# A change to a kernel

A Trainium2 kernel in raw Bass. Each change is traced through the code before it is run; then its result is given, and at the end why.

## The inputs

From the reference program:

~~~python
kernel_name = 'mk_flamingo_gated_d4_seqx_r4_ca3a4e'
~~~

The reference program's inputs, by name, type and shape:

~~~text
x: float32 [2, 1024, 256]
ctx_512: float32 [2, 64, 128]
g_xattn: float32 [4]
g_ffn: float32 [4]
L0_xattn_Wq: float32 [256, 1024]
L0_xattn_Wk: float32 [128, 1024]
L0_xattn_Wv: float32 [128, 1024]
L0_xattn_Wo: float32 [1024, 256]
L0_xattn_bo: float32 [256]
L0_ffn_Wr: float32 [256, 8]
L0_ffn_W1: float32 [8, 256, 1024]
L0_ffn_W2: float32 [8, 1024, 256]
L1_xattn_Wq: float32 [256, 256]
L1_xattn_bq: float32 [256]
L1_xattn_Wk: float32 [128, 256]
L1_xattn_bk: float32 [256]
L1_xattn_Wv: float32 [128, 256]
L1_xattn_bv: float32 [256]
L1_ffn_base_W: float32 [256, 256]
L1_ffn_base_b: float32 [256]
L1_ffn_disc_mu: float32 [8, 256]
L1_ffn_disc_sigma: float32 [8, 256]
L1_ffn_down_W: float32 [8, 256, 64]
L1_ffn_down_b: float32 [8, 64]
L1_ffn_up_W: float32 [8, 64, 256]
L1_ffn_up_b: float32 [8, 256]
L1_ffn_conv_W: float32 [8, 256, 256]
L1_ffn_conv_b: float32 [8, 256]
L2_xattn_Wq: float32 [256, 256]
L2_xattn_Wkv: float32 [512, 128]
L2_xattn_Wo: float32 [256, 256]
L2_ffn_U1: float32 [256, 64]
L2_ffn_V1: float32 [64, 1024]
L2_ffn_b1: float32 [1024]
L2_ffn_U2: float32 [1024, 64]
L2_ffn_V2: float32 [64, 256]
L2_ffn_b2: float32 [256]
L3_xattn_ln1_g: float32 [256]
L3_xattn_ln1_b: float32 [256]
L3_xattn_ln2_g: float32 [256]
L3_xattn_ln2_b: float32 [256]
L3_xattn_a1_wq: float32 [16, 256, 32]
L3_xattn_a1_wk: float32 [16, 256, 32]
L3_xattn_a1_wv: float32 [16, 256, 32]
L3_xattn_a1_li1_w: float32 [512, 256]
L3_xattn_a1_li1_b: float32 [256]
L3_xattn_a1_lnx_g: float32 [256]
L3_xattn_a1_lnx_b: float32 [256]
L3_xattn_a1_lny_g: float32 [256]
L3_xattn_a1_lny_b: float32 [256]
L3_xattn_a1_ln3_g: float32 [256]
L3_xattn_a1_ln3_b: float32 [256]
L3_xattn_a1_li2_w: float32 [256, 1024]
L3_xattn_a1_li2_b: float32 [1024]
L3_xattn_a1_li3_w: float32 [1024, 256]
L3_xattn_a1_li3_b: float32 [256]
L3_xattn_a2_wq: float32 [16, 256, 32]
L3_xattn_a2_wk: float32 [16, 128, 32]
L3_xattn_a2_wv: float32 [16, 128, 32]
L3_xattn_a2_li1_w: float32 [512, 256]
L3_xattn_a2_li1_b: float32 [256]
L3_xattn_a2_lnx_g: float32 [256]
L3_xattn_a2_lnx_b: float32 [256]
L3_xattn_a2_lny_g: float32 [128]
L3_xattn_a2_lny_b: float32 [128]
L3_xattn_a2_ln3_g: float32 [256]
L3_xattn_a2_ln3_b: float32 [256]
L3_xattn_a2_li2_w: float32 [256, 1024]
L3_xattn_a2_li2_b: float32 [1024]
L3_xattn_a2_li3_w: float32 [1024, 256]
L3_xattn_a2_li3_b: float32 [256]
L3_ffn_ln_gamma: float32 [256]
L3_ffn_ln_beta: float32 [256]
L3_ffn_router_w: float32 [256, 8]
L3_ffn_gate_up_w: float32 [8, 256, 2048]
L3_ffn_down_w: float32 [8, 1024, 256]
L3_ffn_shared_gate_up_w: float32 [256, 512]
L3_ffn_shared_down_w: float32 [256, 256]
~~~

## The kernel

This version passes the check below. Parts that the changes do not touch are left out, as marked.

~~~python
from contextlib import ExitStack
import concourse.bass as bass
from concourse import mybir
F32 = mybir.dt.float32
I32 = mybir.dt.int32
BF16 = mybir.dt.bfloat16
ALU = mybir.AluOpType
ACT = mybir.ActivationFunctionType
AX_X = mybir.AxisListType.X
P = 128
D = 256
DC = D // P
B = 2
T = 2048
TILES = T // P
PAIRS = TILES // 2
TOK = T // B
KEYS = 64
# ... lines 19 to 30 left out
    def sem(name):
        taken.append(nc.alloc_semaphore(f"{stage}_{name}"))
        return taken[-1]
# ... lines 34 to 38 left out
    def sb(name, shape, dtype=F32):
        return ctx.enter_context(nc.sbuf_tensor(name, shape, dtype))
# ... lines 41 to 51 left out
        "ps": ctx.enter_context(nc.psum_tensor("banks", [P, 8, 512], F32)),
    }
def plan_weights(core, area, name, make):
    used = 0
    def carve(shape):
# ... lines 57 to 60 left out
        part = core["areas"][area][0:shape[0], used:used + size]
# ... lines 62 to 95 left out
def layer_norm(core, ctx, sem, name, twice=False):
    nc, ps = core["nc"], core["ps"]
    def sb(part, shape):
        return ctx.enter_context(nc.sbuf_tensor(f"{name}_{part}", shape, F32))
# ... lines 100 to 134 left out
    def turn(pe, j, src, bank=7):
# ... lines 136 to 143 left out
    def store(act, j, dsts, bank=7):
# ... lines 145 to 156 left out
def opening(core, a, ctx, sem):
    nc, ps = core["nc"], core["ps"]
    def sb(name, shape):
        return ctx.enter_context(nc.sbuf_tensor(f"open_{name}", shape, F32))
# ... lines 161 to 191 left out
    def gpsimd(pool):
        nc.gpsimd.memset(core["ident"][:, :], 0.0).then_inc(ident_zero, 1)
        pool.wait_ge(ident_zero, 1)
        nc.gpsimd.affine_select(out=core["ident"][:, :], in_=core["ident"][:, :], compare_op=ALU.not_equal,
                                fill=1.0, base=0, pattern=[[-1, P]], channel_multiplier=1).then_inc(ident_made, 1)
# ... lines 197 to 236 left out
def stage_attention(core, a, name, width, scale, plan, following, source, out_tile, gate, bias,
                    norm_out, context, opens=False):
    nc, ps = core["nc"], core["ps"]
    HEADS = 16
    HK = HEADS * KEYS
# ... lines 242 to 248 left out
    with ExitStack() as ctx:
        def sb(part, shape):
            return ctx.enter_context(nc.sbuf_tensor(f"{name}_{part}", shape, F32))
        _, weights_in, weights_total, (finish, bias_row, gb) = plan
        wq_t, wo, turns, wk, wv = finish(sb)
        sem, clear_semaphores = named_semaphores(nc, name)
        w_turned, w_stored = sem("w_turned"), sem("w_stored")
# ... lines 256 to 261 left out
        out_ready, out_added = sem("out_ready"), sem("out_added")
        if narrow:
            ctx_twice_made, values_ready, values_made = sem("ctx_twice_made"), sem("values_ready"), sem("values_made")
            heads_ready, heads_stored = sem("heads_ready"), sem("heads_stored")
# ... lines 266 to 271 left out
        if narrow:
            ctx_twice = sb("ctx_twice", [P, B, 2, KEYS])
            half = sb("half", [P, 2])
            v_blk = sb("v_blk", [P, B, HEADS, width])
            heads = sb("heads", [P, 2, chunks, P])
# ... lines 277 to 281 left out
        pt = sb("pt", [P, 2, HK])
# ... lines 283 to 294 left out
        before = opening(core, a, ctx, sem) if opens else {}
        with nc.Block() as block:
# ... lines 297 to 303 left out
            def _(pool):
# ... lines 305 to 308 left out
                nc.gpsimd.affine_select(out=mask[:, :], in_=mask[:, :], compare_op=ALU.is_ge, fill=0.0, base=0,
                                        pattern=[[-width, per]], channel_multiplier=1).then_inc(mask_set, 1)
                pool.wait_ge(mask_set, 2)
                nc.gpsimd.affine_select(out=mask[:, :], in_=mask[:, :], compare_op=ALU.is_ge, fill=0.0,
                                        base=width - 1, pattern=[[width, per]],
                                        channel_multiplier=-1).then_inc(mask_made, 1)
                if narrow:
# ... lines 316 to 318 left out
                    nc.gpsimd.affine_select(out=half[:, 0:1], in_=half[:, 0:1], compare_op=ALU.is_ge, fill=0.0,
                                            base=KEYS - 1, pattern=[[0, 1]], channel_multiplier=-1).then_inc(mask_made, 1)
                    nc.gpsimd.affine_select(out=half[:, 1:2], in_=half[:, 1:2], compare_op=ALU.is_ge, fill=0.0,
                                            base=-KEYS, pattern=[[0, 1]], channel_multiplier=1).then_inc(mask_made, 1)
# ... lines 323 to 334 left out
            def _(pe):
# ... lines 336 to 363 left out
                if narrow:
# ... lines 365 to 368 left out
                    pe.wait_ge(values_made, B)
                for i in range(TILES + TURN):
# ... lines 371 to 390 left out
                    if narrow and HEADS_OUT <= i < TILES + HEADS_OUT:
# ... lines 392 to 403 left out
                        last.then_inc(heads_ready, 1)
# ... lines 405 to 429 left out
            def _(act):
                if opens:
                    before["scalar"](act)
                for n, (srcs, dst) in enumerate(turns):
                    act.wait_ge(w_turned, n + 1)
                    nc.scalar.activation(dst, ps[:, n % 2, 0:P * len(srcs)], ACT.Copy).then_inc(w_stored, 1)
# ... lines 436 to 445 left out
                for i in range(TILES + TURN):
# ... lines 447 to 449 left out
                    if 2 <= i <= TILES + 1:
                        k = i - 2
                        act.wait_ge(probs_turned, k + 1)
                        if k >= 2:
                            act.wait_ge(heads_ready if narrow else out_ready, k - 1)
                        nc.scalar.activation(pt[:, k % 2, :], ps[:, 4:6, :].rearrange("p a n -> p (a n)"),
                                             ACT.Copy).then_inc(probs_stored, 1)
                    if narrow and HEADS_OUT <= i < TILES + HEADS_OUT:
                        k = i - HEADS_OUT
                        act.wait_ge(heads_ready, k + 1)
                        if k >= 2:
                            act.wait_ge(out_ready, k - 1)
                        copy_bank(nc, heads[:, k % 2].rearrange("p c n -> p (c n)"), ps[:, 7, 0:HEADS * width]).then_inc(heads_stored, 1)
# ... lines 463 to 465 left out
            def _(dve):
# ... lines 467 to 473 left out
                if narrow:
                    nc.vector.tensor_copy(ctx_twice[:, :, :, :], context[:, :].rearrange("p (b k) -> p b k", b=B)
                                          .unsqueeze(2).to_broadcast([P, B, 2, KEYS])).then_inc(ctx_twice_made, 1)
# ... lines 477 to 488 left out
                if narrow:
                    dve.wait_ge(mask_made, 4)
                    for b in range(B):
                        dve.wait_ge(values_ready, b + 1)
                        nc.vector.tensor_tensor(
# ... lines 494 to 496 left out
                            ALU.mult).then_inc(values_made, 1)
# ... lines 498 to 545 left out
def layout_l0(a):
    def layout(carve):
# ... lines 548 to 551 left out
        def finish(sb):
            wq_t = sb("wq_t", [P, 8, D])
# ... lines 554 to 558 left out
def copy_bank(nc, dst, bank_ap):
    return nc.scalar.activation(dst, bank_ap, ACT.Copy)
# ... lines 561 to 573 left out
def stage_top1(core, a, plan, following):
    nc, ps = core["nc"], core["ps"]
# ... lines 576 to 586 left out
    with ExitStack() as ctx:
        def sb(part, shape, dtype=F32):
            return ctx.enter_context(nc.sbuf_tensor(f"{name}_{part}", shape, dtype))
        sem, clear_semaphores = named_semaphores(nc, name)
        made, xn_sent, x_sent, shares_made = sem("made"), sem("xn_sent"), sem("x_sent"), sem("shares_made")
# ... lines 592 to 594 left out
        spread, mapped, places_made = sem("spread"), sem("mapped"), sem("places_made")
# ... lines 596 to 599 left out
        out_ready, y_stored, added = sem("out_ready"), sem("y_stored"), sem("added")
# ... lines 601 to 619 left out
        with nc.Block() as block:
# ... lines 621 to 649 left out
            def _(pool):
                nc.gpsimd.memset(tri[:, :], 1.0).then_inc(made, 1)
                nc.gpsimd.memset(ones[:, :], 1.0).then_inc(made, 1)
                for table, pattern, base, up in ((iota_e, [[1, E]], 0, 0), (iota_lo, [[1, P]], 0, 0),
                                                 (iota_hi, [[1, BLOCKS]], 0, 0),
                                                 (first_token, [[P, TILES]], -NONE, 0), (in_tile, [[0, 1]], 0, 1)):
                    nc.gpsimd.iota(table[:, :], pattern, base=base, channel_multiplier=up,
                                   allow_small_or_imprecise_dtypes=True).then_inc(made, 1)
                pool.wait_ge(made, 7)
                nc.gpsimd.affine_select(out=tri[:, :], in_=tri[:, :], compare_op=ALU.is_gt, fill=0.0, base=0,
                                        pattern=[[1, P]], channel_multiplier=-1).then_inc(made, 1)
                nc.gpsimd.memset(xr[:, :, :, :], 0.0).then_inc(made, 1)
                pool.wait_ge(made, 9)
# ... lines 663 to 681 left out
            def _(pe):
# ... lines 683 to 693 left out
                pe.wait_ge(made, 8)
# ... lines 695 to 701 left out
                for n in range(TILES):
                    if n % (TILES // 2) == 0:
                        pe.wait_ge(spread, n // (TILES // 2) + 1)
# ... lines 705 to 753 left out
            def _(act):
                act.wait_ge(weights_in, weights_total)
                for g in range(T // 512):
                    act.wait_ge(raw_ready, g + 1)
                    copy_bank(nc, raw[:, g * 512:(g + 1) * 512], ps[0:E, g, :]).then_inc(raw_stored, 1)
                act.wait_ge(shifted, 1)
                nc.scalar.activation(pr[:, :, :], pr[:, :, :], ACT.Exp).then_inc(exped, 1)
                act.wait_ge(made, 8)
                act.wait_ge(found, 1)
                nc.scalar.activation(spot[:, :, 1, :], hit[:, :, :], ACT.Copy, scale=in_tile[:, 0:1]).then_inc(in_row, 1)
                def store_rows(t):
# ... lines 765 to 767 left out
                    copy_bank(nc, xrt[:, t % 2].rearrange("p c n -> p (c n)"), ps[:, 7, :]).then_inc(rows_stored, 1)
# ... lines 769 to 787 left out
            def _(dve):
# ... lines 789 to 805 left out
                dve.wait_ge(made, 8)
# ... lines 807 to 838 left out
                for n in range(0, TILES, TILES // 2):
                    tt(low_hot[:, n:n + TILES // 2, :], iota_lo[:, :].unsqueeze(1).to_broadcast([P, TILES // 2, P]),
                       rank[:, n:n + TILES // 2].unsqueeze(2).to_broadcast([P, TILES // 2, P]), ALU.is_equal).then_inc(spread, 1)
# ... lines 842 to 858 left out
def stage_top2(core, a, plan):
    nc, ps = core["nc"], core["ps"]
    name, full, half = "l3f", TOP2_FULL, TOP2_HALF
# ... lines 862 to 880 left out
    with ExitStack() as ctx:
        def sb(part, shape, dtype=F32):
            return ctx.enter_context(nc.sbuf_tensor(f"{name}_{part}", shape, dtype))
        sem, clear_semaphores = named_semaphores(nc, name)
        made, xn_sent, shares_made = sem("made"), sem("xn_sent"), sem("shares_made")
# ... lines 886 to 888 left out
        found, in_row, spread, mapped, places_made = sem("found"), sem("in_row"), sem("spread"), sem("mapped"), sem("places_made")
# ... lines 890 to 896 left out
        out_ready, weighed, y_stored, added = sem("out_ready"), sem("weighed"), sem("y_stored"), sem("added")
# ... lines 898 to 937 left out
        with nc.Block() as block:
# ... lines 939 to 968 left out
            def _(pool):
                nc.gpsimd.memset(tri[:, :], 1.0).then_inc(made, 1)
                nc.gpsimd.memset(ones[:, :], 1.0).then_inc(made, 1)
                nc.gpsimd.memset(xr[:, :, :, :], 0.0).then_inc(made, 1)
                nc.gpsimd.memset(up_to[:, :, :], 1.0).then_inc(made, 1)
                for table, pattern, base, up in ((iota_e, [[1, E]], 0, 0), (iota_t, [[1, max(full, half)]], 0, 0),
                                                 (iota_lo, [[1, P]], 0, 0), (iota_hi, [[1, BLOCKS]], 0, 0),
                                                 (first_token, [[P, TILES]], -NONE, 0), (in_tile, [[0, 1]], 0, 1)):
                    nc.gpsimd.iota(table[:, :], pattern, base=base, channel_multiplier=up,
                                   allow_small_or_imprecise_dtypes=True).then_inc(made, 1)
                pool.wait_ge(made, 10)
                nc.gpsimd.affine_select(out=tri[:, :], in_=tri[:, :], compare_op=ALU.is_gt, fill=0.0, base=0,
                                        pattern=[[1, P]], channel_multiplier=-1).then_inc(made, 1)
                nc.gpsimd.affine_select(out=up_to[:, :, :], in_=up_to[:, :, :], compare_op=ALU.is_gt, fill=0.0, base=1,
                                        pattern=[[1, E], [-1, E]], channel_multiplier=0).then_inc(made, 1)
# ... lines 984 to 1021 left out
            def _(pe):
# ... lines 1023 to 1054 left out
                def count():
                    pe.wait_ge(made, 12)
# ... lines 1057 to 1068 left out
                for n in range(2 * TILES):
                    if n % (TILES // 2) == 0:
                        pe.wait_ge(spread, n // (TILES // 2) + 1)
# ... lines 1072 to 1125 left out
            def _(act):
                act.wait_ge(weights_in, weights_total)
                for g in range(T // 512):
                    act.wait_ge(raw_ready, g + 1)
                    copy_bank(nc, raw[:, g * 512:(g + 1) * 512], ps[0:E, g, :]).then_inc(raw_stored, 1)
                act.wait_ge(shifted, 1)
                nc.scalar.activation(pr[:, :, :], pr[:, :, :], ACT.Exp).then_inc(exped, 1)
                def shared_copy(n):
                    act.wait_ge(s_hid_ready, n + 1)
                    copy_bank(nc, su(n), ps[:, n % 4, :]).then_inc(s_copied, 1)
# ... lines 1136 to 1169 left out
                act.wait_ge(made, 12)
# ... lines 1171 to 1187 left out
            def _(dve):
# ... lines 1189 to 1205 left out
                dve.wait_ge(made, 9)
# ... lines 1207 to 1323 left out
                for n in range(0, 2 * TILES, TILES // 2):
                    tt(low_hot[:, n:n + TILES // 2, :], iota_lo[:, :].unsqueeze(1).to_broadcast([P, TILES // 2, P]),
                       flat(slot)[:, n:n + TILES // 2].unsqueeze(2).to_broadcast([P, TILES // 2, P]), ALU.is_equal).then_inc(spread, 1)
# ... lines 1327 to 1367 left out
def one_head_weights(a):
    def make(carve):
        wq, wq_t = carve([P, DC, D]), carve([P, DC, D])
# ... lines 1371 to 1377 left out
def stage_one_head(core, a, plan, following):
    nc, ps = core["nc"], core["ps"]
    gate = core["gate_attn"][:, 1:2]
    BK = B * KEYS
    with ExitStack() as ctx:
        _, weights_in, weights_total, (wq, wq_t, wk, wv, bq, bk, bv) = plan
        def sb(part, shape):
            return ctx.enter_context(nc.sbuf_tensor(f"l1a_{part}", shape, F32))
        sem, clear_semaphores = named_semaphores(nc, "l1a")
        zeroed, w_ready, w_stored = sem("zeroed"), sem("w_ready"), sem("w_stored")
        kv_ready, kv_stored, fold_ready, fold_stored = sem("kv_ready"), sem("kv_stored"), sem("fold_ready"), sem("fold_stored")
        values_made = sem("values_made")
        scores_ready, centred, exped = sem("scores_ready"), sem("centred"), sem("exped")
        probs_ready, probs_turned, probs_stored = sem("probs_ready"), sem("probs_turned"), sem("probs_stored")
        out_ready, out_added = sem("out_ready"), sem("out_added")
# ... lines 1393 to 1399 left out
        pt = sb("pt", [P, 2, PAIR])
# ... lines 1401 to 1403 left out
        with nc.Block() as block:
# ... lines 1405 to 1413 left out
            def _(pe):
# ... lines 1415 to 1424 left out
                pe.wait_ge(w_stored, 1)
                pe.wait_ge(kv_stored, 1)
                pe.wait_ge(values_made, 1)
# ... lines 1428 to 1436 left out
                for j in range(PAIRS + 4):
# ... lines 1438 to 1460 left out
                    if 2 <= j <= PAIRS + 1:
# ... lines 1462 to 1465 left out
                        for u in range(2):
                            last = nc.tensor.matmul(ps[:, 5 + k % 2, u * D:(u + 1) * D], pt[:, k % 2, u * P:(u + 1) * P],
# ... lines 1468 to 1470 left out
            def _(act):
                act.wait_ge(w_ready, 1)
                copy_bank(nc, wq_t[:, :, :].rearrange("p c d -> p (c d)"), ps[:, 0, :]).then_inc(w_stored, 1)
# ... lines 1474 to 1479 left out
                copy_bank(nc, fold_q[:, :, :].rearrange("p c k -> p (c k)"), ps[:, 3, 0:DC * BK]).then_inc(fold_stored, 1)
                copy_bank(nc, score_bias[:, :], ps[:, 4, 0:BK]).then_inc(fold_stored, 1)
                for j in range(PAIRS + 4):
# ... lines 1483 to 1485 left out
                    if 1 <= j <= PAIRS:
# ... lines 1487 to 1490 left out
                        copy_bank(nc, pt[:, k % 2, :], ps[:, 4, 0:PAIR]).then_inc(probs_stored, 1)
# ... lines 1492 to 1494 left out
            def _(dve):
# ... lines 1496 to 1498 left out
                nc.vector.tensor_tensor(values[:, :], ps[:, 2, 0:D], bv[:, :], ALU.add).then_inc(values_made, 1)
                dve.wait_ge(fold_stored, 2)
                dve.wait_ge(zeroed, 1)
                for j in range(PAIRS + 4):
                    if 3 <= j <= PAIRS + 2:
                        norm_normalise(dve, j - 3, tiles_of(core["x"]), tiles_of(core["xn"]))
                    if 1 <= j <= PAIRS:
# ... lines 1506 to 1509 left out
                        nc.vector.reciprocal(sm[:, k % 2, :], sm[:, k % 2, :])
                        dve.drain()
                        nc.vector.tensor_tensor(own(k), own(k), sm[:, k % 2, :].unsqueeze(2).to_broadcast([P, 2, KEYS]),
                                                ALU.mult).then_inc(probs_ready, 1)
                    if j < PAIRS:
# ... lines 1515 to 1518 left out
                        nc.vector.tensor_tensor(
                            own(j), ps[:, j % 2, 0:2 * KEYS].rearrange("p (u k) -> p u k", u=2),
                            score_bias[:, b * KEYS:(b + 1) * KEYS].unsqueeze(1).to_broadcast([P, 2, KEYS]), ALU.add)
# ... lines 1522 to 1524 left out
                        nc.vector.tensor_tensor(own(j), own(j), mx[:, j % 2, :].unsqueeze(2).to_broadcast([P, 2, KEYS]),
# ... lines 1526 to 1535 left out
def adapter_weights(a):
    R = 64
    def make(carve):
        base = carve([P, DC, D])
# ... lines 1540 to 1542 left out
        loads = [(base[:, :, :], a["L1_ffn_base_W"].rearrange("(c p) d -> p c d", p=P)),
# ... lines 1544 to 1546 left out
        return loads, (base, base_row, mu, sigma, down_b, up_b, conv_b)
    return make
def stage_adapter(core, a, plan, following, beside):
    nc, ps = core["nc"], core["ps"]
    gate = core["gate_ffn"][:, 1:2]
    R = 64
    with ExitStack() as ctx:
        _, weights_in, weights_total, (base, base_row, mu, sigma, down_b, up_b, conv_b) = plan
        def sb(part, shape, dtype=F32):
            return ctx.enter_context(nc.sbuf_tensor(f"l1f_{part}", shape, dtype))
        sem, clear_semaphores = named_semaphores(nc, "l1f")
        made = sem("made")
# ... lines 1559 to 1563 left out
        hid_ready, hid_stored, out_ready, out_added = sem("hid_ready"), sem("hid_stored"), sem("out_ready"), sem("out_added")
# ... lines 1565 to 1571 left out
        wide = sb("wide", [P, 3, DC, B, P])
# ... lines 1573 to 1590 left out
        def turned(dst_part, src, ident_rows, cols):
            return lambda bank: nc.tensor.transpose(ps[0:cols, bank, dst_part:dst_part + ident_rows], src,
                                                    core["ident"][0:ident_rows, 0:ident_rows])
        def product(rows_n, c0, cols, parts):
            def go(bank):
                for n, (lhs, rhs) in enumerate(parts):
                    last = nc.tensor.matmul(ps[0:rows_n, bank, c0:c0 + cols], lhs, rhs, start=(n == 0),
# ... lines 1598 to 1600 left out
        steps = [([turned(dc * D + oc * P, base[:, oc, dc * P:(dc + 1) * P], P, P) for dc in range(DC) for oc in range(DC)],
# ... lines 1602 to 1617 left out
        with nc.Block() as block:
# ... lines 1619 to 1622 left out
            def _(pool):
                nc.gpsimd.memset(down[:, :, :, :], 0.0).then_inc(made, 1)
                nc.gpsimd.memset(up_t[:, :, :, :], 0.0).then_inc(made, 1)
                nc.gpsimd.memset(wide[:, 2], 1.0).then_inc(made, 1)
                nc.gpsimd.memset(down_col[:, :], 0.0).then_inc(made, 1)
                nc.gpsimd.iota(iota_e[:, :], [[1, E]], base=0, channel_multiplier=0,
                               allow_small_or_imprecise_dtypes=True).then_inc(made, 1)
                nc.gpsimd.iota(iota_p[:, :], [[0, 1]], base=0, channel_multiplier=1,
                               allow_small_or_imprecise_dtypes=True).then_inc(made, 1)
                beside["gpsimd"](pool)
                pool.wait_ge(made, 6)
# ... lines 1634 to 1655 left out
            def _(pe):
# ... lines 1657 to 1663 left out
                for b in range(B):
                    for n in range(3 * DC):
                        k, dc = n // DC, n % DC
                        last = nc.tensor.matmul(ps[:, 3, b * E:(b + 1) * E], wide[:, k, dc, b, :], inv_t[:, k, dc, :],
# ... lines 1668 to 1686 left out
                pe.wait_ge(beside["values_made"], 1)
# ... lines 1688 to 1714 left out
            def _(act):
# ... lines 1716 to 1722 left out
                copy_bank(nc, inv_t[:, :, :, :].rearrange("p k c e -> p (k c e)"), ps[:, 2, 0:3 * DC * E]).then_inc(means_wide, 1)
                act.wait_ge(hot_turned, 1)
                copy_bank(nc, hot_t[:, :, :].rearrange("e b n -> e (b n)"), ps[0:E, 2, 0:B * P]).then_inc(hot_stored, 1)
                act.wait_ge(made, 6)
                for n, (_, rows_n, cols, dst) in enumerate(steps):
# ... lines 1728 to 1730 left out
                    if dst is None:
                        last = nc.scalar.activation(
                            down_col[0:R, :], ps[0:R, n % 2, 0:B * P].rearrange("p (b n) -> p b n", b=B)[:, :, 0], ACT.Copy)
                    else:
                        last = copy_bank(nc, dst, ps[0:rows_n, n % 2, 0:cols])
# ... lines 1736 to 1746 left out
            def _(dve):
# ... lines 1748 to 1751 left out
                nc.vector.reciprocal(inv[:, 0, :], sigma[:, :])
# ... lines 1753 to 1762 left out
                dve.wait_ge(made, 6)
                for k in range(2):
                    last = ts(wide[:, k], sums[:, 1 - k].unsqueeze(3).to_broadcast([P, DC, B, P]), 1.0 / TOK, None, ALU.mult)
# ... lines 1766 to 1815 left out
def prepare_narrow(core, ctx, plan):
    nc, ps = core["nc"], core["ps"]
    context = core["ctx_t"]
    _, weights_in, weights_total, (wq, wkv, wo) = plan
    def sb(part, shape):
# ... lines 1821 to 1839 stand in the diff
        nc.gpsimd.affine_select(out=half[:, 0:1], in_=half[:, 0:1], compare_op=ALU.is_ge, fill=0.0,
                                base=KEYS - 1, pattern=[[0, 1]], channel_multiplier=-1).then_inc(half_made, 1)
        nc.gpsimd.affine_select(out=half[:, 1:2], in_=half[:, 1:2], compare_op=ALU.is_ge, fill=0.0,
                                base=-KEYS, pattern=[[0, 1]], channel_multiplier=1).then_inc(half_made, 1)
# ... lines 1844 to 1849 stand in the diff
            for q, src in enumerate(srcs):
                last = nc.tensor.transpose(ps[:, 4 + n, q * P:(q + 1) * P], src, core["ident"][:, :])
            last.then_inc(w_turned, 1)
        pe.wait_ge(w_stored, 1)
        for c in range(DC):
# ... lines 1855 to 1858 left out
        pe.wait_ge(w_stored, 2)
        for b in range(B):
            nc.tensor.matmul(ps[:, 4 + b, 0:D], ctx_twice[:, b].rearrange("p a k -> p (a k)"), wkv_t[:, 1, :],
                             start=True, stop=True).then_inc(values_ready, 1)
    def scalar(act):
        for n, (_, dst) in enumerate(turns):
            act.wait_ge(w_turned, n + 1)
            copy_bank(nc, dst[:, :, :].rearrange("p c n -> p (c n)"), ps[:, 4 + n, :]).then_inc(w_stored, 1)
# ... lines 1867 to 1876 stand in the diff
            for b in range(B):
                last = nc.vector.tensor_tensor(
                    k_blk[:, c, b, :].rearrange("p (e k) -> p e k", e=2),
                    ps[:, 7, c * P + b * KEYS:c * P + (b + 1) * KEYS].unsqueeze(1).to_broadcast([P, 2, KEYS]),
                    odd_even[:, :].unsqueeze(2).to_broadcast([P, 2, KEYS]), ALU.mult)
        last.then_inc(keys_made, 1)
        for b in range(B):
            dve.wait_ge(values_ready, b + 1)
            last = nc.vector.tensor_tensor(
                v_blk[:, b].rearrange("p (m e d) -> p m e d", e=2, d=16),
# ... lines 1887 to 1901 stand in the diff
        sem = prepared["sem"]
# ... lines 1903 to 1916 stand in the diff
                fetch(sp, following)
            @block.gpsimd
            def _(pool):
                for j in range(PAIRS):
                    norm_root(pool, j)
            @block.tensor
# ... lines 1923 to 1929 stand in the diff
                                                    core["xt"][:, dc, PAIR * j:PAIR * (j + 1)],
                                                    start=(dc == 0), stop=(dc == DC - 1))
                    last.then_inc(q_ready, 1)
                def scores(j):
# ... lines 1934 to 1936 left out
                    for u in range(2):
                        for c in range(DC):
                            for g in range(G):
                                lanes = slice(32 * g, 32 * (g + 1))
                                at = (2 * u + c) * 2 * KEYS
                                last = nc.tensor.matmul(ps[:, g, at:at + 2 * KEYS], q[lanes, j % 2, c, u * P:(u + 1) * P],
                                                        k_blk[lanes, c, j // (PAIRS // B), :], start=True, stop=True)
# ... lines 1944 to 1955 left out
                        last.then_inc(probs_turned, 1)
                def values(j):
                    pe.wait_ge(probs_stored, 4 * j + 4)
                    if j >= 1:
# ... lines 1960 to 1975 stand in the diff
                        for c in range(DC):
                            last = nc.tensor.matmul(ps[:, 6, u * D:(u + 1) * D], heads[:, j % 2, u, c, :], wo_t[:, c, :],
                                                    start=(c == 0), stop=(c == DC - 1))
                    last.then_inc(out_ready, 1)
                pe.wait_ge(prepared["w_stored"], 3)
# ... lines 1981 to 1989 stand in the diff
                    if 2 <= j <= PAIRS + 1:
                        output(j - 2)
                    if 1 <= j <= PAIRS:
# ... lines 1993 to 1999 stand in the diff
                        values(j - 1)
            @block.scalar
            def _(act):
                def store_queries(j):
                    act.wait_ge(q_ready, j + 1)
                    copy_bank(nc, q[:, j % 2].rearrange("p c n -> p (c n)"), ps[:, 7, :]).then_inc(q_stored, 1)
                def exponentials(i):
                    act.wait_ge(centred, i + 1)
                    tile = ex[:, i // 2 % 2, i % 2].rearrange("p g k -> p (g k)")
# ... lines 2009 to 2014 stand in the diff
                        store_queries(j + 1)
                    if j < PAIRS:
                        exponentials(2 * j)
                    if 1 <= j <= PAIRS:
                        for n in range(4 * (j - 1), 4 * j):
                            act.wait_ge(probs_turned, n + 1)
                            if j >= 3:
                                act.wait_ge(heads_ready, 2 * (j - 2))
                            copy_bank(nc, pt[:, (j - 1) % 2, n % 4, :], ps[:, 4 + n % 2, :]).then_inc(probs_stored, 1)
                    if j >= 4:
                        norm_store(act, j - 4, [(core["xt"], None, None)])
                    if j < PAIRS:
# ... lines 2027 to 2032 stand in the diff
                        if u == 0:
                            dve.wait_ge(scores_ready, j + 1)
                        s = ps[:, 0:G, u * 4 * KEYS:(u + 1) * 4 * KEYS].rearrange("p g (h k) -> p g h k", k=KEYS)
                        nc.vector.tensor_reduce(mx[:, i % 2], s, AX_X, ALU.max)
                        dve.drain()
                        if j >= 2:
                            dve.wait_ge(probs_turned, 4 * (j - 2) + 2 * u + 2)
# ... lines 2040 to 2045 stand in the diff
                        x2 = pair_of(core["x"], k)
                        nc.vector.scalar_tensor_tensor(x2, ps[:, 6, :], gate, x2, ALU.mult, ALU.add).then_inc(out_added, 1)
                        dve.drain()
                        norm_measure(dve, k, tiles_of(core["x"]))
                    if 3 <= j <= PAIRS + 2:
                        norm_normalise(dve, j - 3, tiles_of(core["x"]), tiles_of(core["xn"]))
# ... lines 2052 to 2064 stand in the diff
    def make(carve):
        u1, v1 = carve([P, DC, R]), carve([P, FC // 2, P])
        u2, v2 = carve([P, FC, R]), carve([P, D])
        b1, b2 = carve([P, FC]), carve([P, D])
        loads = [(u1[:, :, :], a["L2_ffn_U1"].rearrange("(c p) r -> p c r", p=P)),
# ... lines 2070 to 2076 left out
def stage_low_rank(core, a, plan, following):
    nc, ps = core["nc"], core["ps"]
    gate = core["gate_ffn"][:, 2:3]
    R = 64
    with ExitStack() as ctx:
        _, weights_in, weights_total, (u1, v1, u2, v2, b1, b2) = plan
        def sb(part, shape):
            return ctx.enter_context(nc.sbuf_tensor(f"l2f_{part}", shape, F32))
        sem, clear_semaphores = named_semaphores(nc, "l2f")
        bias_made, bias_added = sem("bias_made"), sem("bias_added")
        p_ready, p_stored, hid_ready, hid_stored = sem("p_ready"), sem("p_stored"), sem("hid_ready"), sem("hid_stored")
        q_ready, q_stored, out_ready, out_added = sem("q_ready"), sem("q_stored"), sem("out_ready"), sem("out_added")
# ... lines 2089 to 2093 left out
        with nc.Block() as block:
# ... lines 2095 to 2156 left out
            def _(act):
                act.wait_ge(weights_in, weights_total)
                def store_p(j):
# ... lines 2160 to 2162 left out
                    copy_bank(nc, pr[:, j % 2, :], ps[:, 6 + j % 2, 0:PAIR]).then_inc(p_stored, 1)
                store_p(0)
                for j in range(PAIRS + 1):
# ... lines 2166 to 2175 left out
                    if 1 <= j <= PAIRS:
# ... lines 2177 to 2180 left out
                        copy_bank(nc, qr[:, k % 2, :], ps[:, 4, 0:PAIR]).then_inc(q_stored, 1)
# ... lines 2182 to 2196 left out
GROUPS = L3_HEADS // GROUP
ENTRIES = B * GROUPS
KC = TOK // P
# ... lines 2200 to 2206 left out
def self_project_weights(a):
    HD = L3_HEADS * L3_WIDTH
# ... lines 2209 to 2237 left out
def stage_self_project(core, a, x1, scratch, entry, plan):
    nc, ps = core["nc"], core["ps"]
    q_k_parts, v_scratch, out_scratch = scratch
    HD = L3_HEADS * L3_WIDTH
    BANKS = HD // PAIR
    with ExitStack() as ctx:
        _, weights_in, weights_total, (wq, wk, wv, ln1, gb) = plan
        def sb(part, shape, dtype=F32):
            return ctx.enter_context(nc.sbuf_tensor(f"l3p_{part}", shape, dtype))
        sem, clear_semaphores = named_semaphores(nc, "l3p")
# ... lines 2248 to 2259 left out
        with nc.Block() as block:
# ... lines 2261 to 2330 left out
            def _(act):
# ... lines 2332 to 2339 left out
                def mid(k, m):
                    act.wait_ge(rest_made, 2 * BANKS * k + m + 1)
                    copy_bank(nc, parts[k % 2][1][:, m, :], rest[:, m, :]).then_inc(mid_made, 1)
                for j in range(PAIRS + 1):
                    if j < PAIRS:
                        norm2_store(act, j, [(core["xt"], gb[:, 0, :], gb[:, 1, :]), (yt, gb[:, 2, :], gb[:, 3, :])])
                    if j >= 1:
# ... lines 2347 to 2352 left out
                        for u in range(2):
                            act.wait_ge(v_ready, 2 * k + u + 1)
                            copy_bank(nc, vs[:, k % 2, u, :], ps[:, 4 + u, :]).then_inc(v_stored, 1)
# ... lines 2356 to 2393 left out
def stage_self_attention(core, scratch, entry, following):
    nc, ps = core["nc"], core["ps"]
    q_k_parts, v_scratch, out_scratch = scratch
    R, W = GROUP, L3_WIDTH
# ... lines 2398 to 2425 left out
    with ExitStack() as ctx:
        def sb(part, shape, dtype=F32):
            return ctx.enter_context(nc.sbuf_tensor(f"l3s_{part}", shape, dtype))
        loaded, stack, values = entry
        pt = sb("pt", [P, 2, R, KC, P])
# ... lines 2431 to 2436 left out
        sem, clear_semaphores = named_semaphores(nc, "l3s")
        scores_ready, measured, exped, inverted = sem("scores_ready"), sem("measured"), sem("exped"), sem("inverted")
        masked, turned, stored = sem("masked"), sem("turned"), [sem("stored0"), sem("stored1")]
        spread, out_ready, scaled = sem("spread"), sem("out_ready"), sem("scaled")
        out_sent = [sem("out_sent0"), sem("out_sent1")]
        with nc.Block() as block:
# ... lines 2443 to 2454 left out
            def _(pool):
                def spread_inverse(w):
                    pool.wait_ge(inverted, w + 1)
                    if w >= 2:
                        pool.wait_ge(out_ready, w - 1)
                    nc.gpsimd.tensor_copy(spread_inv[:, w % 2], inv[:, w % 2, :].unsqueeze(2).to_broadcast([P, R, W])).then_inc(spread, 1)
# ... lines 2461 to 2467 left out
                for v in range(ENTRIES * UNITS + OUT + 2):
# ... lines 2469 to 2476 left out
                    nc.gpsimd.affine_select(out=ex[v % RING][:, si * P:(si + 1) * P], in_=ex[v % RING][:, si * P:(si + 1) * P],
                                            compare_op=ALU.is_gt, fill=0.0, base=0, pattern=[[1, P]],
                                            channel_multiplier=-1).then_inc(masked, 1)
            @block.tensor
            def _(pe):
# ... lines 2482 to 2506 left out
                def output(w):
# ... lines 2508 to 2517 left out
                    pe.wait_ge(spread, w + 1)
# ... lines 2519 to 2561 left out
            def _(act):
                for v in range(ENTRIES * UNITS + OUT + 1):
# ... lines 2564 to 2566 left out
                    if v < ENTRIES * UNITS:
                        act.wait_ge(measured, v + 1)
                        if v >= RING:
                            act.wait_ge(turned, turned_through(v - RING))
                            act.wait_ge(inverted, v // R - 1)
# ... lines 2572 to 2575 left out
            def _(dve):
                for v in range(ENTRIES * UNITS + OUT + 1):
# ... lines 2578 to 2585 left out
                    if R <= v <= ENTRIES * UNITS and v % R == 0:
                        w = v // R - 1
                        dve.wait_ge(exped, v)
                        if w >= 2:
                            dve.wait_ge(spread, w - 1)
                        nc.vector.reciprocal(inv[:, w % 2, :], sm[:, w % 2 * R:w % 2 * R + R]).then_inc(inverted, 1)
# ... lines 2592 to 2617 left out
def stage_mlp(core, x1, xo, second, plan, following, front=None, heads_scratch=None):
    nc, ps = core["nc"], core["ps"]
# ... lines 2620 to 2622 left out
    with ExitStack() as ctx:
        _, weights_in, weights_total, (w2, b2, w3, b3, gb, ln2) = plan
        def sb(part, shape):
            return ctx.enter_context(nc.sbuf_tensor(f"{name}_{part}", shape, F32))
        sem, clear_semaphores = named_semaphores(nc, name)
        summed, hid_ready, hid_stored = sem("summed"), sem("hid_ready"), sem("hid_stored")
        out_ready, out_added = sem("out_ready"), sem("out_added")
        if front:
# ... lines 2631 to 2635 left out
            heads = sb("heads", [P, 4, GROUPS, PAIR])
# ... lines 2637 to 2798 left out
def layout_l3(a):
    def layout(carve):
        HD = L3_HEADS * L3_WIDTH
# ... lines 2802 to 2806 left out
        def finish(sb):
            wq_t = sb("wq_t", [P, HD // P, D])
# ... lines 2809 to 2828 left out
def build_program(nc, a, out):
    a = dict(a, out=out)
    with ExitStack() as ctx:
        ctx.enter_context(nc.allow_non_contiguous_dma(reason="vectors of up to 1024 values, one per partition"))
        core = make_core(nc, ctx)
# ... lines 2834 to 2857 left out
        with ExitStack() as narrow_ctx:
            prepared = prepare_narrow(core, narrow_ctx, plans["l2a"])
# ... lines 2860 to 2893 left out
~~~

## The check

Each version is built for the chip and then run in the instruction-level simulator with its race detector on. The run must end, and the outputs must be finite and agree with the reference within bounds. A version can fail by a data race, a semaphore race, a deadlock, NaN or inf, wrong values, a read of memory that it has not written, or a refusal by the build. The simulator fills memory that was never written with NaN and refuses most reads of bytes that still belong to an earlier tile.

## Change 1, to the kernel above

~~~diff
--- before.py
+++ after.py
@@ -1821,19 +1821,22 @@
         return ctx.enter_context(nc.sbuf_tensor(f"l2a_{part}", shape, F32))
     sem, clear_semaphores = named_semaphores(nc, "l2a")
     mask_set, mask_made, half_made = sem("mask_set"), sem("mask_made"), sem("half_made")
+    pick_set, pick_made = sem("pick_set"), sem("pick_made")
     w_turned, w_stored = sem("w_turned"), sem("w_stored")
     ctx_twice_made, keys_ready, keys_made = sem("ctx_twice_made"), sem("keys_ready"), sem("keys_made")
     values_ready, values_made = sem("values_ready"), sem("values_made")
     mask, odd_even, half = sb("mask", [P, 8]), sb("odd_even", [P, 2]), sb("half", [P, 2])
     wkv_t, wo_t, wq_t = sb("wkv_t", [P, 2, D]), sb("wo_t", [P, DC, D]), sb("wq_t", [P, DC, D])
     ctx_twice = sb("ctx_twice", [P, B, 2, KEYS])
-    k_blk, v_blk, one_blk = sb("k_blk", [P, DC, B, 2 * KEYS]), sb("v_blk", [P, B, D]), sb("one_blk", [P, 32])
+    k_blk, v_blk, one_blk = sb("k_blk", [P, DC, B, 2 * KEYS]), sb("v_blk", [P, B, D]), sb("one_blk", [P, 4, 2, 4, 4])
+    pick = sb("pick", [P, 4, P])
     turns = [([wkv[:, c, :] for c in range(4)], wkv_t),
              ([wo[:, oc, c * P:(c + 1) * P] for c in range(DC) for oc in range(DC)], wo_t),
              ([wq[:, oc, c * P:(c + 1) * P] for c in range(DC) for oc in range(DC)], wq_t)]
     def gpsimd(pool):
         nc.gpsimd.memset(mask[:, :], 1.0).then_inc(mask_set, 1)
         nc.gpsimd.memset(half[:, :], 1.0).then_inc(mask_set, 1)
+        nc.gpsimd.memset(pick[:, :, :], 0.0).then_inc(pick_set, 1)
         pool.wait_ge(mask_set, 2)
         nc.gpsimd.affine_select(out=mask[:, :], in_=mask[:, :], compare_op=ALU.is_ge, fill=0.0, base=0,
                                 pattern=[[-16, 8]], channel_multiplier=1).then_inc(mask_set, 1)
@@ -1844,6 +1847,9 @@
         pool.wait_ge(mask_set, 3)
         nc.gpsimd.affine_select(out=mask[:, :], in_=mask[:, :], compare_op=ALU.is_ge, fill=0.0, base=15,
                                 pattern=[[16, 8]], channel_multiplier=-1).then_inc(mask_made, 1)
+        pool.wait_ge(pick_set, 1)
+        nc.gpsimd.affine_select(out=pick[:, :, :], in_=pick[:, :, :], compare_op=ALU.not_equal, fill=1.0, base=0,
+                                pattern=[[-4, 4], [-16, 8], [0, 16]], channel_multiplier=1).then_inc(pick_made, 1)
     def tensor(pe):
         pe.wait_ge(weights_in, weights_total)
         for n, (srcs, _) in enumerate(turns):
@@ -1867,10 +1873,12 @@
     def vector(dve):
         nc.vector.tensor_copy(ctx_twice[:, :, :, :], context[:, :].rearrange("p (b k) -> p b k", b=B)
                               .unsqueeze(2).to_broadcast([P, B, 2, KEYS])).then_inc(ctx_twice_made, 1)
+        nc.vector.memset(one_blk[:, :, :, :, :], 0.0)
         dve.wait_ge(mask_made, 1)
         nc.vector.tensor_reduce(odd_even[:, :], mask[:, :].rearrange("p (g e) -> p e g", e=2), AX_X, ALU.add)
         dve.wait_ge(half_made, 2)
-        nc.vector.tensor_copy(one_blk[:, :].rearrange("p (e d) -> p e d", e=2), half[:, :].unsqueeze(2).to_broadcast([P, 2, 16]))
+        for n in range(4):
+            nc.vector.tensor_copy(one_blk[:, n, :, n, :], half[:, :].unsqueeze(2).to_broadcast([P, 2, 4]))
         dve.drain()
         dve.wait_ge(keys_ready, 1)
         for c in range(DC):
@@ -1887,15 +1895,15 @@
                 ps[:, 4 + b, 0:D].rearrange("p (m e d) -> p m e d", e=2, d=16),
                 half[:, :].unsqueeze(1).unsqueeze(3).to_broadcast([P, 8, 2, 16]), ALU.mult)
         last.then_inc(values_made, 1)
-    made = (wq_t, wo_t, k_blk, v_blk, one_blk)
+    made = (wq_t, wo_t, k_blk, v_blk, one_blk, pick)
     return {"gpsimd": gpsimd, "tensor": tensor, "scalar": scalar, "vector": vector, "made": made,
-            "keys_made": keys_made, "values_made": values_made, "w_stored": w_stored,
+            "keys_made": keys_made, "pick_made": pick_made, "values_made": values_made, "w_stored": w_stored,
             "sem": sem, "clear": clear_semaphores}
 def stage_narrow(core, prepared, following):
     nc, ps = core["nc"], core["ps"]
     gate = core["gate_attn"][:, 2:3]
     G = 4
-    wq_t, wo_t, k_blk, v_blk, one_blk = prepared["made"]
+    wq_t, wo_t, k_blk, v_blk, one_blk, pick = prepared["made"]
     with ExitStack() as ctx:
         def sb(part, shape):
             return ctx.enter_context(nc.sbuf_tensor(f"l2a_{part}", shape, F32))
@@ -1903,14 +1911,15 @@
         q_ready, q_stored = sem("q_ready"), sem("q_stored")
         scores_ready, centred, exped = sem("scores_ready"), sem("centred"), sem("exped")
         probs_turned, probs_stored = sem("probs_turned"), sem("probs_stored")
-        heads_ready, sums_read, heads_made = sem("heads_ready"), sem("sums_read"), sem("heads_made")
+        heads_ready, inverted, heads_made = sem("heads_ready"), sem("inverted"), sem("heads_made")
+        spread, spread_stored = sem("spread"), sem("spread_stored")
         out_ready, out_added = sem("out_ready"), sem("out_added")
         (norm_measure, norm_root, norm_normalise, norm_turn, norm_store,
          norm_stored) = layer_norm(core, ctx, sem, "l2a_norm")
         q = sb("q", [P, 2, DC, PAIR])
         ex, mx = sb("ex", [P, 2, 2, G, 4 * KEYS]), sb("mx", [P, 2, G, 4])
         pt = sb("pt", [P, 2, 4, 512])
-        inverse, heads = sb("inverse", [P, 512]), sb("heads", [P, 2, 2, DC, P])
+        inverse, wide, heads = sb("inverse", [P, P]), sb("wide", [P, 512]), sb("heads", [P, 2, 2, DC, P])
         with nc.Block() as block:
             @block.sync
             def _(sp):
@@ -1923,7 +1932,7 @@
             def _(pe):
                 def queries(j):
                     if j >= 3:
-                        pe.wait_ge(sums_read, j - 2)
+                        pe.wait_ge(spread_stored, j - 2)
                     for c in range(DC):
                         for dc in range(DC):
                             last = nc.tensor.matmul(ps[:, 7, c * PAIR:(c + 1) * PAIR], wq_t[:, dc, c * P:(c + 1) * P],
@@ -1960,16 +1969,32 @@
                         pe.wait_ge(out_added, j)
                     if j >= 3:
                         pe.wait_ge(norm_stored, j - 2)
-                    for bank, weights in ((7, None), (6, v_blk)):
-                        for u in range(2):
-                            for c in range(DC):
-                                for g in range(G):
-                                    part = 32 * (4 * c + g)
-                                    w = one_blk[:, :] if weights is None else weights[:, j // (PAIRS // B), part:part + 32]
-                                    n, m = 2 * u + g // 2, 2 * (g % 2) + c
-                                    last = nc.tensor.matmul(ps[32 * g:32 * (g + 1), bank, (2 * u + c) * P:(2 * u + c + 1) * P],
-                                                            w, pt[:, j % 2, n, m * P:(m + 1) * P], start=True, stop=True)
-                        last.then_inc(heads_ready, 1)
+                    def probs(u, c, g):
+                        n, m = 2 * u + g // 2, 2 * (g % 2) + c
+                        return pt[:, j % 2, n, m * P:(m + 1) * P]
+                    for u in range(2):
+                        for n in range(4):
+                            for g in range(G):
+                                last = nc.tensor.matmul(ps[32 * g:32 * (g + 1), 7, u * 64:(u + 1) * 64],
+                                                        one_blk[:, n].rearrange("p e c r -> p (e c r)"),
+                                                        probs(u, n // 2, g)[:, n % 2 * 64:(n % 2 + 1) * 64],
+                                                        start=(n == 0), stop=(n == 3))
+                    last.then_inc(heads_ready, 1)
+                    for u in range(2):
+                        for c in range(DC):
+                            for g in range(G):
+                                part = 32 * (4 * c + g)
+                                last = nc.tensor.matmul(ps[32 * g:32 * (g + 1), 6, (2 * u + c) * P:(2 * u + c + 1) * P],
+                                                        v_blk[:, j // (PAIRS // B), part:part + 32], probs(u, c, g),
+                                                        start=True, stop=True)
+                    last.then_inc(heads_ready, 1)
+                def spread_inverse(j):
+                    pe.wait_ge(inverted, j + 1)
+                    banks = ps[:, 7, :].rearrange("p (u n t) -> p u n t", u=2, n=4)
+                    for n in range(4):
+                        last = nc.tensor.matmul(banks[:, :, n, :], pick[:, n, :], inverse[:, :],
+                                                start=True, stop=True)
+                    last.then_inc(spread, 1)
                 def output(j):
                     pe.wait_ge(heads_made, j + 1)
                     for u in range(2):
@@ -1981,9 +2006,12 @@
                 pe.wait_ge(prepared["keys_made"], 1)
                 queries(0)
                 pe.wait_ge(prepared["values_made"], 1)
+                pe.wait_ge(prepared["pick_made"], 1)
                 for j in range(PAIRS + 4):
                     if j < PAIRS:
                         scores(j)
+                    if 2 <= j <= PAIRS + 1:
+                        spread_inverse(j - 2)
                     if j + 1 < PAIRS:
                         pe.wait_ge(q_stored, j + 1)
                         queries(j + 1)
@@ -1993,7 +2021,7 @@
                         turn(j - 1)
                     if j >= 4:
                         pe.wait_ge(q_stored, min(j + 2, PAIRS))
-                        pe.wait_ge(sums_read, min(j - 1, PAIRS))
+                        pe.wait_ge(spread_stored, min(j - 1, PAIRS))
                         norm_turn(pe, j - 4, tiles_of(core["xn"]))
                     if 1 <= j <= PAIRS:
                         pe.wait_ge(q_stored, min(j + 2, PAIRS))
@@ -2009,6 +2037,11 @@
                     nc.scalar.activation(tile, tile, ACT.Exp, scale=16 ** -0.5).then_inc(exped, 1)
                 store_queries(0)
                 for j in range(PAIRS + 4):
+                    if 2 <= j <= PAIRS + 1:
+                        act.wait_ge(spread, j - 1)
+                        if j >= 3:
+                            act.wait_ge(heads_made, j - 2)
+                        copy_bank(nc, wide[:, :], ps[:, 7, :]).then_inc(spread_stored, 1)
                     if j + 1 < PAIRS:
                         if j >= 1:
                             act.wait_ge(scores_ready, j)
@@ -2027,6 +2060,12 @@
                         exponentials(2 * j + 1)
             @block.vector
             def _(dve):
+                def scale_heads(k):
+                    dve.wait_ge(spread_stored, k + 1)
+                    if k >= 2:
+                        dve.wait_ge(out_ready, k - 1)
+                    nc.vector.tensor_tensor(heads[:, k % 2].rearrange("p u c n -> p (u c n)"), ps[:, 6, :], wide[:, :],
+                                            ALU.mult).then_inc(heads_made, 1)
                 for j in range(PAIRS + 4):
                     for u in range(2 if j < PAIRS else 0):
                         i = 2 * j + u
@@ -2040,6 +2079,10 @@
                         nc.vector.tensor_tensor(ex[:, j % 2, u].rearrange("p g (h k) -> p g h k", k=KEYS), s,
                                                 mx[:, i % 2].unsqueeze(3).to_broadcast([P, G, 4, KEYS]),
                                                 ALU.subtract).then_inc(centred, 1)
+                        if u == 0 and j >= 2:
+                            scale_heads(j - 2)
+                    if PAIRS <= j <= PAIRS + 1:
+                        scale_heads(j - 2)
                     if 2 <= j <= PAIRS + 1:
                         k = j - 2
                         dve.wait_ge(out_ready, k + 1)
@@ -2052,13 +2095,9 @@
                     if 1 <= j <= PAIRS:
                         k = j - 1
                         dve.wait_ge(heads_ready, 2 * k + 1)
-                        nc.vector.reciprocal(inverse[:, :], ps[:, 7, :]).then_inc(sums_read, 1)
-                        dve.drain()
-                        dve.wait_ge(heads_ready, 2 * k + 2)
-                        if k >= 2:
-                            dve.wait_ge(out_ready, k - 1)
-                        nc.vector.tensor_tensor(heads[:, k % 2].rearrange("p u c n -> p (u c n)"), ps[:, 6, :], inverse[:, :],
-                                                ALU.mult).then_inc(heads_made, 1)
+                        if k >= 1:
+                            dve.wait_ge(spread, k)
+                        nc.vector.reciprocal(inverse[:, :], ps[:, 7, 0:P]).then_inc(inverted, 1)
         prepared["clear"]()
 def low_rank_weights(a):
     R = 64
~~~

### Trace

1. The hunks in order.
- prepare_narrow adds `pick_set` and `pick_made`. It reshapes `one_blk` to [P,4,2,4,4] and adds `pick` [P,4,P]. Pool gains a memset and an affine_select of `pick`.
- The DVE part memsets `one_blk`, then makes four copies into it. `made` and the returned dictionary carry the new names.
- stage_narrow replaces `sums_read` with `inverted`, and adds `spread` and `spread_stored`. `inverse` shrinks to [P,128] and `wide` [P,512] is new.
- PE `queries` waits on `spread_stored`. `values` writes its sums to bank 7 columns 0:128, and `spread_inverse` writes all of bank 7.
- ACT copies bank 7 to `wide`. DVE `scale_heads` moves to the next trip, and the reciprocal reads 128 columns.

2. Are the sum weights right? `one_blk[:, n, :, n, :]` receives `half` over [P,2,4]. Flattened as `(e c r)`, output row 16e+4c+r is nonzero only for c=n. The moving operand is `probs(u, n // 2, g)` at token half n%2. So partition 32g+16e+4n+r, column 64u+t, holds the sum for c=n//2, token 64(n%2)+t and key half e. Every one of the 128 partitions gets a positive softmax sum, so the reciprocal has no zero and a zero weight never meets inf.

3. Do the accumulation flags hold? For u=0 and quadrant g, n=0 has start and n=1..3 add. The other g's are other quadrants of bank 7. u=1 starts after u=0 has finished; per the Trainium skill's PSUM page, a starting matmul clears bits over bank × quadrant and leaves the data. Columns 0:64 therefore survive. In `spread_inverse` each matmul is a complete group on its own columns, so a later clear costs nothing.

4. Does the spread land where `wide` needs it? The affine expression is p-4n-16a, with 16 repeats of b. `not_equal` keeps 0 except where p=16a+4n, which gets 1. Output row 16a+b takes inverse[16a+4n], and 16a=32g+16e, which is the r=0 row of step 2. Destination columns are 256u+64n+t, that is (2u+c)·128+64h+t with n=2c+h, exactly bank 6's layout. The values agree.

5. Are the operand shapes legal? `banks[:, :, n, :]` is [P,2,64] against a moving [P,128]: 128 elements each, inside one bank. The affine_select has output free dims 4×128 and pattern 4×8×16: 512 each. The counts match, though the dimension lists do not. The Trainium skill does not say whether a builder compares them, and no printed line shows a refusal. A small doubt remains.

6. Is `pick` built in order? Memset increments `pick_set`, and `pool.wait_ge(pick_set, 1)` precedes the read by affine_select, so the Q7 cores are ordered. PE waits for `pick_made` before the loop. `sem` comes from the same named set as `clear`.

7. DVE memset of `one_blk`, then copies into the same bytes with no drain. Can the memset land late? Between them stand the waits for `mask_made` and `half_made` and a tensor_reduce. This is write after write on a strict FIFO queue. The Vector page describes a flush before the next operation starts, and its measured staleness concerns reads of the previous instruction's output, removed by one intervening DVE op. Here such an op exists. The four copies write disjoint bytes. The later `dve.drain()` and `values_made` cover PE's read. This is the thinnest order in the change, but it stands.

8. First trips over bank 7.
- PE j=0: queries(1) after `q_stored` 1.
- j=1: queries(2), turn(0), `q_stored` 3, values(0). DVE at the end of j=1 waits `heads_ready` 1 and increments `inverted` to 1.
- j=2: scores(2), `inverted` 1, spread(0) overwrites bank 7 after the reciprocal has read it. ACT waits `spread` 1, copies, `spread_stored` 1. queries(3) waits `spread_stored` 1. DVE, after centred 5, runs scale_heads(0) and sets `heads_made` to 1. output(0), then the addition gives `out_added` 1, and values(1) waits it and `q_stored` 4. The reciprocal for k=1 waits `heads_ready` 3 and `spread` 1.

9. Middle trip j=5. spread(3) waits `inverted` 4, set by DVE at the end of j=4. ACT waits `spread` 4 and `heads_made` 3, which scale_heads(2) set at j=4, then stores 4. queries(6) waits 4. norm_turn(1) waits `spread_stored` min(4,8)=4 and `q_stored` 7, which ACT's store_queries(6) gives. values(4) waits `norm_stored` 2 from norm_store(1). Bank 7 passes from one use to the next with no overlap.

10. Could that middle trip lock? ACT needs spread(3), which follows scores(5) on PE. Lines 1934 to 1936 are left out, so its waits are unseen, but they are unchanged. DVE waits in scale_heads after incrementing centred 11, and ACT's copy needs no j=5 DVE result, so it can come first. ACT then reaches exponentials(10), already centred. output(3) follows `heads_made` 4. No cycle appears.

11. Last trips. j=8: the DVE u loop is empty and `PAIRS <= j` gives scale_heads(6). values(7) and the reciprocal k=7 set `inverted` to 8. j=9: spread(7), ACT stores 8, scale_heads(7), output(7), and norm_turn(5) waits `spread_stored` 8. j=10 and 11 repeat that met wait. All eight are made and consumed.

12. The removed wait `heads_ready` 2k+2 guarded bank 6. scale_heads(k) waits `spread_stored` k+1, which follows ACT's wait on `spread` k+1. The spread matmul is behind the bank 6 matmuls on PE, and the TensorE page says matmuls complete in program order. The read is ordered. PE's next bank 6 write is output(k), behind `heads_made` k+1.

13. Buffer reuse. `inverse` is rewritten at k after `spread` k, so spread(k-1) has read it. `wide` is rewritten at j after `heads_made` j-2, that is scale_heads(j-3). `heads` keeps its `out_ready` k-1 wait. scale_heads reads one PSUM tensor and one SBUF tensor, both legal. ACT reads bank 7 while DVE handles bank 6 or 0 to 3. DVE returns to bank 7 only after values(k), itself behind later PE waits on `spread_stored`.

14. Space grows by about 2.4 KiB in prepare_narrow and 0.5 KiB in stage_narrow; the total cannot be formed from the printed lines.

15. Weighing. The arithmetic, bank 7 order and semaphore counts all close. The riskiest new access is bank 6 in scale_heads, closed by `dve.wait_ge(spread_stored, k + 1)`. Residual doubt lies with the undrained memset of `one_blk` under the race detector and with the shapes of step 5. The forecast is a pass.

Verdict before the run: it passes the check (chance of passing: 75 in 100).

### Result

The version failed with a data race.

~~~text
RaceCondition: Single-core race (core 0)
WRITE(l2a_one_blk) without proper synchronization with prior op WRITE(l2a_one_blk) which is DVE instruction #519, but this WRITE is only synchronized with DVE instructions through #516.
Prior Instruction I-3603 : DVE Memset out=[dt.float32@l2a_one_blk_set:[[128, 128], [1, 128]]] mode=Const constant=0 
Current Instruction I-3607 : DVE TensorCopy wait:S[l2a_half_made]>=2 out=[dt.float32@l2a_one_blk_set:[[128, 128], [16, 2], [1, 4]]] in=[dt.float32@l2a_half_set:[[2, 128], [1, 2], [0, 4]]] 
~~~

## Trying a fix

DVE instruction #519 (I-3603) is the added `nc.vector.memset(one_blk[:, :, :, :, :], 0.0)`: 128 elements per partition. I-3607 is the first added copy into `one_blk[:, n, :, n, :]`, `[16, 2], [1, 4]`, inside them. Its wait on `half_made` orders Pool's work, and the `tensor_reduce` between carries no ordering, so DVE is known complete only through #516. Step 7 saw the missing drain but wrongly trusted queue order. Before the change one copy wrote the tile alone. The repair has to complete the memset before all four copies. One drain before the loop does so; the copies start 36 elements apart and span 20, so they need none between them. `pick` waits on `pick_set`; rewrites of `inverse`, `wide` and `heads` are ordered through other engines.

~~~diff
--- before.py
+++ after.py
@@ -1878,4 +1878,5 @@
         nc.vector.tensor_reduce(odd_even[:, :], mask[:, :].rearrange("p (g e) -> p e g", e=2), AX_X, ALU.add)
         dve.wait_ge(half_made, 2)
+        dve.drain()
         for n in range(4):
             nc.vector.tensor_copy(one_blk[:, n, :, n, :], half[:, :].unsqueeze(2).to_broadcast([P, 2, 4]))
~~~

The drain completes the memset before any of the four copies, and the existing drain after them still precedes `keys_made`, on which PE waits. It adds no semaphore, count or space, and waits only for earlier DVE work, so it cannot close a cycle. The remaining risk is a second fault later in `stage_narrow`, in the bank 7 hand-over or the values, which the first stop hid; the recount finds none. Chance of passing: 86 in 100.

The patched version passed the check.

The run confirms that the drain closes the reported pair and that nothing behind it stops the check; the patched version was not run on a chip. The patch cures the fault and keeps the whole change. It gives up only the overlap of the memset and the `tensor_reduce` into `odd_even` with the first copy. No other printed place shows the same slip.

## Why change 1 failed

The rule comes from the message: queue order on DVE does not order two overlapping writes, and the pair needs a drain or a completion wait. Before the change `one_blk` had a single writer, with a drain behind it.

Whether a chip would be harmed is unclear (not run). The Vector page's stale cases are reads of a just-written result, removed by one intervening DVE op, and a `tensor_reduce` stands here.

The trace in hindsight. Step 7 found the exact pair and wrongly closed it with "but it stands". Its grounds, "This is write after write on a strict FIFO queue" and "Here such an op exists", are true of the code but do not order the pair for the check. It carried the page's remark about an intervening op, measured for a read after a write, over to what the race detector accepts. It also leaned on the flush, which the same page calls "not a data-visibility fence".

The printed code showed the gap. `nc.vector.memset(one_blk...)` increments nothing, and no `dve.drain()` stands before the copies. Elsewhere the kernel drains between dependent DVE operations, as `stage_one_head` does with `reciprocal(sm...)`, `dve.drain()`, then the multiply.

Step 15 still listed the undrained memset as a residual doubt, yet the forecast was a pass.

The patched version keeps the 4×128 against 4×8×16 `affine_select` that step 5 doubted, and it passed the check.

To carry over. When a change adds a raw-Bass DVE write followed by another DVE access to any of the same bytes, look between them for a drain, a wait on the completion of the write or of a later DVE compute instruction, or a chain of waits through another engine that starts from such a completion. Here the waits were for Pool work that did not follow the memset, and neither they nor the unrelated DVE op in between satisfied the race detector.
